# A change to a kernel

A Trainium2 kernel in Tile for eight cores. Each change is traced through the code before it is run; then its result is given, and at the end why.

## The inputs

From the reference program:

~~~python
kernel_name = 'mk_macaron_d2_jaxref_r8_421d48'
~~~

The reference program's inputs, by name, type and shape, before any split over the cores:

~~~text
L0_attn_hidden_states: bfloat16 [4, 512, 256]
L0_attn_q_w: bfloat16 [256, 256]
L0_attn_q_b: bfloat16 [256]
L0_attn_k_w: bfloat16 [256, 256]
L0_attn_k_b: bfloat16 [256]
L0_attn_v_w: bfloat16 [256, 256]
L0_attn_v_b: bfloat16 [256]
L0_attn_o_w: bfloat16 [256, 256]
L0_attn_o_b: bfloat16 [256]
L0_ffn_router_w: bfloat16 [32, 256]
L0_ffn_gate_w: bfloat16 [32, 96, 256]
L0_ffn_up_w: bfloat16 [32, 96, 256]
L0_ffn_down_w: bfloat16 [32, 256, 96]
L1_attn_D_param: bfloat16 [256]
L1_attn_log_dt: bfloat16 [256]
L1_attn_A_real_log: bfloat16 [256, 8]
L1_attn_A_imag: bfloat16 [256, 8]
L1_attn_C_re: bfloat16 [256, 8]
L1_attn_C_im: bfloat16 [256, 8]
L1_ffn_gate_w: bfloat16 [8, 256]
L1_ffn_shared_wg: bfloat16 [352, 256]
L1_ffn_shared_wu: bfloat16 [352, 256]
L1_ffn_shared_wd: bfloat16 [256, 352]
L1_ffn_exp_wg: bfloat16 [8, 176, 256]
L1_ffn_exp_wu: bfloat16 [8, 176, 256]
L1_ffn_exp_wd: bfloat16 [8, 256, 176]
~~~

## The kernel

This version passes the check below.

~~~python
import numpy as np
import ml_dtypes
from concourse import mybir
from concourse.masks import make_identity
AX = ("core_a", "core_b", "hbm")
BF = mybir.dt.bfloat16
HF = mybir.dt.float16
F32 = mybir.dt.float32
ACT = mybir.ActivationFunctionType
OP = mybir.AluOpType
GROUPS = [list(range(8))]
def input_shard_spec():
    return {
        "L0_attn_hidden_states": (None, AX, None),
        "L0_attn_q_w": (AX, None),
        "L0_attn_k_w": (AX, None),
        "L0_attn_v_w": (AX, None),
        "L0_attn_o_w": (AX, None),
        "L0_ffn_gate_w": (AX, None, None),
        "L0_ffn_up_w": (AX, None, None),
        "L0_ffn_down_w": (AX, None, None),
        "L1_ffn_shared_wg": (AX, None),
        "L1_ffn_shared_wu": (AX, None),
        "L1_ffn_shared_wd": (None, AX),
        "L1_ffn_exp_wg": (AX, None, None),
        "L1_ffn_exp_wu": (AX, None, None),
        "L1_ffn_exp_wd": (AX, None, None),
    }
def kernel(tc, ins, outs):
    from contextlib import ExitStack
    with ExitStack() as es:
        build(tc, ins, outs, es)
class Op:
    def __init__(self, eng, cost, fn, lat, table, takes, bias):
        self.eng, self.cost, self.fn, self.lat = eng, cost, fn, lat
        self.table, self.takes, self.bias = table, takes, bias
        self.deps, self.users = [], []
        self.path = 0.0
        self.locks = None
        self.delay = 0.0
        self.end = None
class Slots:
    def __init__(self, n):
        self.free = [0.0] * n
class Plan:
    LAT = {"PE": 0.2, "ACT": 0.19, "DVE": 0.13, "POOL": 0.1, "DQ": 0.35, "SP": 0.0, "IN": 0.0}
    def __init__(self):
        self.ops = []
        self.writers, self.readers = {}, {}
        self.slot_users = {}
        self.bias = 0.0
    def op(self, eng, cost, fn=None, r=(), w=(), table=None, takes=None, after=(), lat=None, bias=None):
        o = Op(eng, cost, fn, self.LAT[eng] if lat is None else lat, table, takes, self.bias if bias is None else bias)
        deps = set(after)
        for k in r:
            deps.update(self.writers.get(k, ()))
        for k in w:
            deps.update(self.writers.get(k, ()))
            deps.update(self.readers.get(k, ()))
        for k in r:
            self.readers.setdefault(k, []).append(o)
        for k in w:
            self.writers[k] = [o]
            self.readers[k] = []
        for k in (*r, *w):
            if k in self.slot_users:
                self.slot_users[k].append(o)
        if takes is not None:
            self.slot_users[takes[1]] = [o]
        o.deps = list(deps)
        for d in deps:
            d.users.append(o)
        self.ops.append(o)
        return o
    def schedule(self):
        for o in reversed(self.ops):
            o.path = o.cost + max((u.path + o.lat for u in o.users), default=0.0)
        for o in self.ops:
            o.prio = o.path + o.bias
        left = {o: len(o.deps) for o in self.ops}
        avail = [o for o in self.ops if not o.deps]
        free = {}
        table, lock = None, None
        held = {k: list(v) for k, v in self.slot_users.items()}
        holder = {}
        order = []
        while avail:
            best = None
            per = {}
            for o in avail:
                t = 0.0
                for d in o.deps:
                    t = max(t, d.end + (d.lat if d.eng != o.eng or o.eng not in ("PE", "DQ") else 0.0))
                t += o.delay
                if o.takes is not None:
                    f = min(o.takes[0].free)
                    if f == float("inf"):
                        continue
                    t = max(t, f)
                if lock is not None and o.table == "silu":
                    continue
                ready = t
                if o.table is not None and o.table != table:
                    ready = t - 1.283
                st = max(free.get(o.eng, 0.0), ready)
                per.setdefault(o.eng, []).append((st, t, o))
            for e, c in per.items():
                t0 = min(x[0] for x in c)
                win = 0.12 if e != "PE" else 0.06
                st, t, o = max((x for x in c if x[0] <= t0 + (0.3 if x[2].prio > 2000 else win)), key=lambda x: x[2].prio)
                while True:
                    fits = [x for x in c if x[0] < st - 1e-6 and x[0] + x[2].cost <= st + 0.02 and (x[2].table is None or x[2].table == table)]
                    if not fits:
                        break
                    st, t, o = max(fits, key=lambda x: x[2].prio)
                if best is None or st < best[0]:
                    best = (st, t, o)
            assert best is not None, "the plan holds every slot"
            st, t, o = best
            avail.remove(o)
            if o.table is not None:
                if o.table != table:
                    st += 1.283
                    table = o.table
                st = max(st, t)
            if o.locks is not None:
                lock = o.locks or None
            o.start = st
            o.end = st + o.cost
            free[o.eng] = o.end
            if o.takes is not None:
                slots, key = o.takes
                i = slots.free.index(min(slots.free))
                slots.free[i] = float("inf")
                holder[key] = (slots, i)
            for key in list(holder):
                h = held[key]
                if o in h:
                    h.remove(o)
                    if not h:
                        slots, i = holder.pop(key)
                        slots.free[i] = max(u.end + u.lat for u in self.slot_users[key])
            order.append(o)
            for u in o.users:
                left[u] -= 1
                if not left[u]:
                    avail.append(u)
        assert len(order) == len(self.ops)
        order.sort(key=lambda o: o.start)
        return order
class Buf:
    def __init__(self, make):
        self.make, self.tile = (make, None) if callable(make) else (None, make)
    def __getitem__(self, i):
        if self.tile is None:
            self.tile = self.make()
        return self.tile[i]
def build(tc, ins, outs, es):
    nc = tc.nc
    V, S, P, T, SY = nc.vector, nc.scalar, nc.gpsimd, nc.tensor, nc.sync
    es.enter_context(tc.manual_schedule())
    const = es.enter_context(tc.sbuf_pool(name="const", bufs=1))
    work = es.enter_context(tc.sbuf_pool(name="work", bufs=6))
    pg_pool = es.enter_context(tc.psum_pool(name="pg", bufs=2))
    pu_pool = es.enter_context(tc.psum_pool(name="pu", bufs=2))
    px_pool = es.enter_context(tc.psum_pool(name="px", bufs=1))
    pm_pool = es.enter_context(tc.psum_pool(name="pm", bufs=2))
    slots = {"pg": Slots(2), "pu": Slots(2), "pm": Slots(2), "sg": Slots(8), "h1": Slots(8), "h": Slots(12)}
    pools = {"pg": pg_pool, "pu": pu_pool, "pm": pm_pool, "sg": work, "h1": work, "h": work}
    plan = Plan()
    plan.bias = 5000.0
    op = plan.op
    uid = [0]
    def st(shape, dt, name=None):
        uid[0] += 1
        return Buf(const.tile(list(shape), dt, name=f"{name or 't'}_{uid[0]}"))
    def rot(kind, shape, dt):
        b = Buf(lambda: pools[kind].tile(list(shape), dt, name=kind, **({"bufs": len(slots[kind].free)} if pools[kind] is work else {})))
        return b, (slots[kind], b)
    gn = st([128, 3, 256], BF, "gn")
    un = st([128, 3, 256], BF, "un")
    xin = st([128, 2, 256], BF, "xin")
    dn = st([128, 2, 4, 96], BF, "dn")
    rn = st([40, 256], BF, "rn")
    sel = st([128, 8, 128], HF, "sel")
    an = st([128, 256], BF, "an")
    bias = st([128, 4, 256], BF, "bias")
    gn1 = st([128, 2, 2, 256], BF, "gn1")
    dn1 = st([128, 2, 220], BF, "dn1")
    cst = st([128, 38], BF, "cst")
    sv = st([128, 2, 2], BF, "sv")
    sm = st([128, 4, 2, 8], BF, "sm")
    sel_np = (np.arange(32)[:, None] == (np.arange(1024) // 32)[None, :]).astype(np.float16)
    sel_d = nc.inline_tensor(sel_np, name="sel")
    cst_np = np.zeros((128, 38), np.float32)
    pp = np.arange(128)
    cst_np[:, 0:32] = (pp[:, None] % 32 // 16 == np.arange(32)[None, :] // 16)
    cst_np[:, 32:34] = (pp[:, None] % 32 // 16 == np.arange(2)[None, :])
    cst_np[:, 34:38] = (pp[:, None] // 32 == np.arange(4)[None, :])
    cst_d = nc.inline_tensor(cst_np.astype(ml_dtypes.bfloat16), name="cst")
    gsr = ins["L0_ffn_gate_w"][:, :, :].flatten_outer_dims().rearrange("(p c) h -> p c h", p=128)
    usr = ins["L0_ffn_up_w"][:, :, :].flatten_outer_dims().rearrange("(p c) h -> p c h", p=128)
    SY.dma_start(out=xin[:], in_=ins["L0_attn_hidden_states"][:, :, :].flatten_outer_dims().rearrange("(s p) h -> p s h", s=2))
    S.dma_start(out=gn[:, 0], in_=gsr[:, 0])
    SY.dma_start(out=un[:, 0], in_=usr[:, 0])
    S.dma_start(out=gn[:, 1:3], in_=gsr[:, 1:3])
    SY.dma_start(out=un[:, 1:3], in_=usr[:, 1:3])
    SY.dma_start(out=rn[0:32, :], in_=ins["L0_ffn_router_w"][:, :])
    SY.dma_start(out=rn[32:40, :], in_=ins["L1_ffn_gate_w"][:, :])
    idb_t = st([128, 128], BF, "idb")
    make_identity(nc, idb_t[:])
    idb = idb_t[:]
    idh = st([128, 128], HF, "idh")
    V.tensor_copy(out=idh[:], in_=idb)
    warm = st([128, 1], F32, "warm")
    V.memset(warm[:], 0.0)
    S.activation(out=warm[:], in_=warm[:], func=ACT.Silu)
    V.memset(sel[:].rearrange("p r c -> p (r c)"), 0.0)
    SY.dma_start(out=sel[0:32].rearrange("p r c -> p (r c)"), in_=sel_d[:, :])
    negh = st([128, 1], F32, "negh")
    P.memset(negh[:], -0.5)
    idc = st([128, 128], BF, "idc")
    V.tensor_scalar(out=idc[:], in0=idb, scalar1=1.0 / 64, scalar2=None, op0=OP.mult)
    wpad = []
    for s in range(2):
        wq = st([128, 128], HF, "wpad")
        P.memset(wq[:], 0.0)
        wpad.append(wq)
    onesrow = st([128, 128], BF, "onesrow")
    P.memset(onesrow[:], 0.0)
    P.memset(onesrow[0:33, :], 1.0)
    minus1 = st([128, 1], F32, "minus1")
    smallrow = st([128, 128], BF, "smallrow")
    P.memset(smallrow[:], 0.0)
    P.memset(smallrow[0:1, :], 1.0 / 64)
    P.memset(bias[:], 0.0)
    vxs, bds = [], []
    for s in range(2):
        vx = st([128, 2, 8, 34], BF, "vx")
        for b in range(2):
            V.memset(vx[:, b].rearrange("p g c -> p (g c)"), 0.0)
            V.memset(vx[64 * b:64 * b + 64, b, :, 32:34], 1.0)
        vxs.append(vx)
        bd = st([128, 4, 4, 32], BF, "bd")
        bds.append(bd)
    convb = st([128, 2, 448], HF, "convb")
    P.memset(convb[:, :, 0:192], 0.0)
    def load_rest():
        SY.dma_start(out=dn[:, 0], in_=ins["L0_ffn_down_w"][:, 0:128, :].rearrange("e h i -> h e i"))
        SY.dma_start(out=dn[:, 1], in_=ins["L0_ffn_down_w"][:, 128:256, :].rearrange("e h i -> h e i"))
        for j, nm in enumerate(("q", "k", "v", "o")):
            SY.dma_start(out=an[32 * j:32 * j + 32, :], in_=ins[f"L0_attn_{nm}_w"][:, :])
        for j, nm in enumerate(("q", "k", "v", "o")):
            SY.dma_start(out=bias[0:1, j, :], in_=ins[f"L0_attn_{nm}_b"][:].unsqueeze(0))
        SY.dma_start(out=cst[:], in_=cst_d[:, :])
        for j, nm in enumerate(("g", "u")):
            ew = ins[f"L1_ffn_exp_w{nm}"]
            SY.dma_start(out=gn1[:, j, 0, :], in_=ew[0, 0:128, :])
            SY.dma_start(out=gn1[0:48, j, 1, :], in_=ew[0, 128:176, :])
            SY.dma_start(out=gn1[48:92, j, 1, :], in_=ins[f"L1_ffn_shared_w{nm}"][:, :])
        SY.dma_start(out=dn1[:, :, 0:176], in_=ins["L1_ffn_exp_wd"][0].rearrange("(k p) i -> p k i", p=128))
        SY.dma_start(out=dn1[:, :, 176:220], in_=ins["L1_ffn_shared_wd"][:, :].rearrange("(k p) i -> p k i", p=128))
        SY.dma_start(out=sv[:, 0, :], in_=ins["L1_attn_log_dt"][:].rearrange("(k p) -> p k", p=128))
        SY.dma_start(out=sv[:, 1, :], in_=ins["L1_attn_D_param"][:].rearrange("(k p) -> p k", p=128))
        for j, nm in enumerate(("A_real_log", "A_imag", "C_re", "C_im")):
            SY.dma_start(out=sm[:, j], in_=ins[f"L1_attn_{nm}"][:, :].rearrange("(k p) n -> p k n", p=128))
    for i, (key, at) in enumerate((("x", 11.1), ("gn0", 11.4), ("un0", 11.9), ("gn", 12.4), ("rn", 13.0), ("sel", 14.0), ("later", 16.3), ("an", 23.6),
                                   ("bias", 23.7), ("cst", 28.3), ("gn1", 30.5), ("dn1", 31.2), ("sm", 33.5))):
        plan.writers[key] = [op("IN", 0.0, lat=at, bias=1000.0 - i)]
    qw = st([128, 2, 256], BF, "qw")
    g1p = st([128, 2, 2, 14, 128], BF, "g1p")
    gu_all = [st([128, 8, 2, 2, 128], BF, "gu_all") for b in range(3)]
    d_all = [st([128, 8, 256], BF, "d_all") for b in range(3)]
    a_all = st([128, 8, 2, 128], BF, "a_all")
    g1_all = st([128, 8, 2, 2, 220], BF, "g1_all")
    d1_all = st([128, 13, 256], BF, "d1_all")
    d1_last = st([96, 256], BF, "d1_last")
    kvas = [st([128, 8, 136], BF, "kva") for s in range(2)]
    evs = [st([128, 8, 256], BF, "ev") for s in range(2)]
    gu_s = [st([128, 2, 2, 128], BF, "gu_s") for b in range(3)]
    d_s = [st([128, 256], BF, "d_s") for b in range(3)]
    a_s = st([128, 2, 128], BF, "a_s")
    g1_s = st([128, 2, 2, 220], BF, "g1_s")
    d1_t = st([128, 2, 256], BF, "d1_t")
    d1_s = st([16, 14, 256], BF, "d1_s")
    rT = st([128, 2, 40], BF, "rT")
    everything = [*gu_all, *d_all, a_all, g1_all, d1_all, d1_last, *kvas, *evs]
    cc = es.enter_context(tc.collective(replica_groups=GROUPS, shared_outs=[t[:] for t in everything], sems=len(everything) + 5))
    sems = list(cc.sems)
    last_send = [None]
    last_dq = []
    def send(key, src_keys, full, out, src, us, pat="R p f -> S p R f", in_order=True, part=None):
        sem = sems.pop(0)
        def go():
            inc = cc.remote_dma_broadcast_einops(out, src() if callable(src) else src, remote_sem=sem, repeat=pat)
            cc.wait_inc(sem, inc, acquire=[full[:] if part is None else part])
        t = op("POOL", 0.06, go, r=src_keys, lat=0.45, after=[last_send[0]] if in_order and last_send[0] else [])
        last_send[0] = t
        q = op("DQ", us, None, w=[key], after=[t, *last_dq])
        last_dq[:] = [q]
        return q
    def transpose_send(kind, key, parts, width, eng, dst, dst_key, cost, dt=BF, pes=0.06):
        shape, fill, src_keys = parts
        b, takes = rot(kind, shape, dt)
        op("PE", pes * width, lambda: fill(b), r=src_keys, w=[b], takes=takes)
        f = V.tensor_copy if eng == "DVE" else S.copy
        op(eng, cost, lambda: f(out=dst, in_=b[:]), r=[b], w=[dst_key])
    def fill_gu(c):
        def f(b):
            for j, src in enumerate((gn, un)):
                for k in range(2):
                    T.transpose(b[:][:, j, k, :], src[:, c, 128 * k:128 * k + 128], idb)
        return f
    def fill_d(c):
        def f(b):
            for k in range(2):
                T.transpose(b[:][:, k, :], dn[:, k].rearrange("p e (i b) -> p b (e i)", b=3)[:, c], idb)
        return f
    def gu(c):
        transpose_send("pg", None, ([128, 2, 2, 128], fill_gu(c), ["gn" if c else "gn0"]), 4, "DVE", gu_s[c][:], f"gu_s{c}", 0.331, pes=0.12)
        send(f"gu{c}", [f"gu_s{c}"] + ["later"] * (c == 2), gu_all[c], gu_all[c][:].rearrange("p r a k c -> p r (a k c)"), gu_s[c][:].rearrange("p a k c -> p (a k c)"), 2.913)
    def dw(c):
        transpose_send("pm", None, ([128, 2, 128], fill_d(c), ["dn"]), 2, "ACT", d_s[c][:].rearrange("p (k h) -> p k h", k=2), f"d_s{c}", 0.264, pes=0.12)
        send(f"d{c}", [f"d_s{c}"], d_all[c], d_all[c][:], d_s[c][:], 1.456)
    def fill_gu0(src):
        def f(b):
            for k in range(2):
                T.transpose(b[:][:, k, :], src[:, 0, 128 * k:128 * k + 128], idb)
        return f
    for j, (nm, src) in enumerate((("gn0", gn), ("un0", un))):
        transpose_send("pg", None, ([128, 2, 128], fill_gu0(src), [nm]), 2, "DVE", gu_s[0][:, j], f"gu_s0{j}", 0.2, pes=0.12)
        send(f"gu0{j}", [f"gu_s0{j}"], gu_all[0], gu_all[0][:, :, j].rearrange("p r k c -> p r (k c)"), gu_s[0][:, j].rearrange("p k c -> p (k c)"), 1.456, part=gu_all[0][:, :, j])
    op("DVE", 0.06, lambda: V.memset(dn[:, :, 0, 0:1], 0.0), r=["gu_s01"], w=["dn_go"])
    pd, tkd = rot("pu", [128, 4, 128], F32)
    def spin():
        for i in range(4):
            T.matmul(pd[:][:, i, :], lhsT=idb, rhs=idb, start=True, stop=True)
    op("PE", 0.43, spin, r=["un0"], w=[pd], takes=tkd)
    ld = op("SP", 1.0, load_rest, r=["dn_go"])
    last_dq[:] = [op("DQ", 1.1, None, w=["dn"], after=[ld, *last_dq], lat=1.0)]
    plan.bias = 2900.0
    gu(1)
    gu(2)
    dw(0)
    dw(1)
    dw(2)
    def fill_r(b):
        for k in range(2):
            T.transpose(b[:][:, k, :], rn[:, 128 * k:128 * k + 128], idb[0:40, 0:40])
    plan.bias = 2900.0
    transpose_send("pm", None, ([128, 2, 40], fill_r, ["rn"]), 2, "DVE", rT[:], "rT", 0.106)
    def fill_a(b):
        for k in range(2):
            T.transpose(b[:][:, k, :], an[:, 128 * k:128 * k + 128], idb)
    transpose_send("pm", None, ([128, 2, 128], fill_a, ["an"]), 2, "ACT", a_s[:], "a_s", 0.264)
    send("a", ["a_s"], a_all, a_all[:].rearrange("p r k c -> p r (k c)"), a_s[:].rearrange("p k c -> p (k c)"), 1.456)
    op("POOL", 0.55, lambda: P.tensor_copy(out=qw[:].rearrange("p k (r c) -> p k r c", r=8), in_=a_all[:, :, :, 0:32].rearrange("p r k c -> p k r c")), r=["a"], w=["qw"])
    plan.bias = 950.0
    def fill_g1(j):
        def f(b):
            for k in range(2):
                T.transpose(b[:][:, k, 0:128], gn1[:, j, 0, 128 * k:128 * k + 128], idb)
                T.transpose(b[:][:, k, 128:220], gn1[0:92, j, 1, 128 * k:128 * k + 128], idb[0:92, 0:92])
        return f
    for j in range(2):
        transpose_send("pm", None, ([128, 2, 220], fill_g1(j), ["gn1"]), 4, "ACT", g1_s[:, j], f"g1_s{j}", 0.418)
    b_d1, tk = rot("pm", [128, 2, 256], BF)
    def fill_d1():
        for k in range(2):
            T.transpose(b_d1[:][:, 0, 128 * k:128 * k + 128], dn1[:, k, 0:128], idb)
            T.transpose(b_d1[:][0:92, 1, 128 * k:128 * k + 128], dn1[:, k, 128:220], idb)
    def copy_d1():
        S.copy(out=d1_t[:, 0, :], in_=b_d1[:][:, 0, :])
        S.copy(out=d1_t[0:92, 1, :], in_=b_d1[:][0:92, 1, :])
    def dma_d1():
        for b in range(14):
            m = 16 if b < 13 else 12
            q = 16 * (b % 8)
            SY.dma_start(out=d1_s[0:m, b, :], in_=d1_t[q:q + m, b // 8, :])
    op("PE", 0.25, fill_d1, r=["dn1"], w=[b_d1], takes=tk)
    op("ACT", 0.53, copy_d1, r=[b_d1], w=["d1_t"])
    op("SP", 7.0, dma_d1, r=["d1_t"], w=["d1_s"], lat=3.0)
    def arrange(j, k, b0, b1):
        def f():
            P.tensor_copy(
                out=g1p[:, j, k, b0:b1, :].rearrange("p b (r c) -> p b r c", r=8),
                in_=g1_all[:, :, j, k, 16 * b0:16 * b1].rearrange("p r (b c) -> p b r c", b=b1 - b0))
        return f
    def arrange_last(j, k):
        def f():
            P.tensor_copy(out=g1p[:, j, k, 13, 0:96].rearrange("p (r c) -> p r c", r=8), in_=g1_all[:, :, j, k, 208:220])
        return f
    def send_d1(after):
        last_send[0] = after
        send("d1", ["d1_s"], d1_all, d1_all[:].rearrange("p b h -> p (b h)"), d1_s[:, 0:13, :].rearrange("p b h -> p (b h)"), 2.367, pat="R p f -> S (R p) f")
        send("d1l", ["d1_s"], d1_last, d1_last[:], d1_s[0:12, 13, :], 0.137, pat="R p f -> S (R p) f")
    def arrange_all(after):
        for b0, b1 in ((11, 13), (0, 4), (4, 8), (8, 11)):
            for j in range(2):
                for k in range(2):
                    op("POOL", 0.06 + 0.125 * (b1 - b0), arrange(j, k, b0, b1), r=["g1"], after=[after], w=[("g1p", j, k, b0)])
                    if b0 == 11:
                        op("POOL", 0.2, arrange_last(j, k), r=["g1"], after=[after], w=[("g1p", j, k, 13)])
    smf, svf = st((128, 4, 2, 8), F32), st((128, 2, 2), F32)
    dt_, ar, re, er = st((128, 2), F32), st((128, 2, 8), F32), st((128, 2, 8), F32), st((128, 2, 8), F32)
    ang, rnd, cs, z = (st((128, 2, 2, 8), F32) for _ in range(4))
    nr, t1, t2, c1, c2, mr, mi, q1, q2, inv = (st((128, 2, 8), F32) for _ in range(10))
    wr, wi, taps = st((128, 4, 2, 8), F32), st((128, 4, 2, 8), F32), st((128, 4, 2), F32)
    diag = st([128, 4, 2, 128], HF, "diag")
    MAGIC = 12582912.0
    PI = 3.1415925
    dtb = dt_[:].unsqueeze(2).to_broadcast([128, 2, 8])
    def tt(o, a, b, f):
        P.tensor_tensor(out=o, in0=a, in1=b, op=f)
    def ts(o, a, s1, s2, f0, f1):
        P.tensor_scalar(out=o, in0=a, scalar1=s1, scalar2=s2, op0=f0, op1=f1)
    def pool(cost, *fs, r=(), w=(), after=()):
        def go():
            for f in fs:
                f()
        return op("POOL", cost, go, r=["tapq", *r], w=["tapq", *w], after=after)
    op("POOL", 0.35, lambda: (P.tensor_copy(out=smf[:], in_=sm[:]), P.tensor_copy(out=svf[:], in_=sv[:])), r=["sm"], w=["smf"])
    def exps_a():
        S.activation(out=dt_[:], in_=svf[:, 0, :], func=ACT.Exp)
        S.activation(out=ar[:], in_=smf[:, 0], func=ACT.Exp)
    def exps_b():
        S.activation(out=er[:], in_=re[:], func=ACT.Exp, scale=-1.0)
    ai, cr, ci = smf[:, 1], smf[:, 2], smf[:, 3]
    def cmul(orr, oi, a_r, a_i, b_r, b_i):
        pool(0.55, lambda: tt(t1[:], a_r, b_r, OP.mult), lambda: tt(t2[:], a_i, b_i, OP.mult))
        pool(0.55, lambda: tt(orr, t1[:], t2[:], OP.subtract), lambda: tt(t1[:], a_r, b_i, OP.mult))
        pool(0.55, lambda: tt(t2[:], a_i, b_r, OP.mult), lambda: tt(oi, t1[:], t2[:], OP.add))
    def tap_ops(after):
        plan.bias = 0.0
        pool(0.5, lambda: tt(ang[:, 1], smf[:, 1], dtb, OP.mult),
             lambda: ts(ang[:, 0], ang[:, 1], float(np.pi / 2), 0.0, OP.add, OP.add), r=["exps_a"], after=[after])
        pool(0.5, lambda: ts(rnd[:], ang[:], float(1 / (2 * np.pi)), MAGIC, OP.mult, OP.add),
             lambda: ts(rnd[:], rnd[:], -MAGIC, float(-2 * np.pi), OP.add, OP.mult))
        pool(0.6, lambda: tt(ang[:], ang[:], rnd[:], OP.add), lambda: ts(ang[:], ang[:], PI, -PI, OP.min, OP.max))
        op("ACT", 0.12, lambda: S.activation(out=cs[:], in_=ang[:], func=ACT.Sin), r=["tapq"], w=["sin"], table="silu")
        pool(0.5, lambda: tt(z[:], cs[:], er[:].unsqueeze(1).to_broadcast([128, 2, 2, 8]), OP.mult),
             lambda: ts(nr[:], z[:, 0], -1.0, 0.0, OP.add, OP.add), r=["sin", "exps_b"])
        cmul(c1[:], c2[:], cr, ci, nr[:], z[:, 1])
        pool(0.4, lambda: ts(mr[:], ar[:], -1.0, 0.0, OP.mult, OP.add), lambda: ts(mi[:], ai, -1.0, 0.0, OP.mult, OP.add))
        cmul(q1[:], q2[:], c1[:], c2[:], mr[:], mi[:])
        pool(0.6, lambda: tt(t1[:], ar[:], ar[:], OP.mult), lambda: tt(t2[:], ai, ai, OP.mult), lambda: tt(t1[:], t1[:], t2[:], OP.add))
        op("DVE", 0.17, lambda: V.reciprocal(out=inv[:], in_=t1[:]), r=["tapq"], w=["inv"])
        pool(0.4, lambda: tt(wr[:, 0], q1[:], inv[:], OP.mult), lambda: tt(wi[:, 0], q2[:], inv[:], OP.mult), r=["inv"])
        for j in range(3):
            cmul(wr[:, j + 1], wi[:, j + 1], wr[:, j], wi[:, j], z[:, 0], z[:, 1])
        def total():
            V.tensor_reduce(out=taps[:], in_=wr[:], axis=mybir.AxisListType.X, op=OP.add)
            V.tensor_scalar(out=taps[:], in0=taps[:], scalar1=2.0 / 64, scalar2=None, op0=OP.mult)
            V.scalar_tensor_tensor(out=taps[:, 0, :], in0=svf[:, 1, :], scalar=1.0 / 64, in1=taps[:, 0, :], op0=OP.mult, op1=OP.add)
        op("DVE", 0.6, total, r=["tapq"], w=["taps"])
        for j in range(4):
            for k in range(2):
                def mk(j=j, k=k):
                    P.tensor_scalar(out=diag[:, j, k, :], in0=idh[:], scalar1=taps[:, j, k:k + 1], scalar2=0.0, op0=OP.mult, op1=OP.add)
                op("POOL", 0.34, mk, r=["taps"], w=[("diag", j, k)])
        plan.bias = chain_bias(1)
    phase = [0]
    stats = [None, None]
    normed = [None, None]
    def chain_bias(s):
        return 3000.0 - 500.0 * s
    xp = [Buf(px_pool.tile([128, 256], F32, name=f"xp{s}")) for s in range(2)]
    x = [(xin[:, 0, :], "x", 1.0), (xin[:, 1, :], "x", 1.0)]
    def accumulate(s, lhsT, rhs, start=False):
        T.matmul(xp[s][:], lhsT=lhsT, rhs=rhs, start=start, stop=True, skip_group_check=True)
    def residual(s):
        x[s] = (xp[s][:], xp[s], 1.0 / 64)
    def layernorm_T(s, dst, dst_key, eng="ACT"):
        xa, xk, scale = x[s]
        s6, mv, ve, rs = st([128, 6], F32), st([128, 2], F32), st([128, 1], F32), st([128, 1], F32)
        xn = st([128, 256], HF, "xn")
        op("DVE", 0.335, lambda: V.bn_stats(out=s6[:], in_=xa), r=[xk], w=[s6])
        op("DVE", 0.075, lambda: V.bn_aggr(out=mv[:], in_=s6[:]), r=[s6], w=[mv])
        op("DVE", 0.069, lambda: V.tensor_scalar(out=ve[:], in0=mv[:, 1:2], scalar1=1e-5 * scale * scale, scalar2=None, op0=OP.add), r=[mv], w=[ve])
        stats[s] = op("POOL", 0.505, lambda: P.tensor_tensor(out=rs[:], in0=ve[:], in1=negh[:], op=OP.pow), r=[ve], w=[rs])
        normed[s] = op("DVE", 0.323 if xk == "x" else 0.45, lambda: V.tensor_scalar(out=xn[:], in0=xa, scalar1=mv[:, 0:1], scalar2=rs[:], op0=OP.subtract, op1=OP.mult), r=[xk, mv, rs], w=[xn])
        b, takes = rot("pm", [128, 2, 128], HF)
        def tr():
            for k in range(2):
                T.transpose(b[:][:, k, :], xn[:, 128 * k:128 * k + 128], idh[:])
        op("PE", 0.13, tr, r=[xn], w=[b], takes=takes)
        if eng == "ACT":
            op("ACT", 0.264, lambda: S.copy(out=dst, in_=b[:]), r=[b], w=[dst_key])
        else:
            op("DVE", 0.2, lambda: V.tensor_copy(out=dst, in_=b[:]), r=[b], w=[dst_key])
    def norm(s, eng="ACT"):
        xT = st([128, 2, 128], HF, "xT")
        layernorm_T(s, xT[:], xT, eng)
        return xT
    def router(xT, n0, n):
        b, takes = rot("pm", [128, n], F32)
        def mm():
            for k in range(2):
                T.matmul(b[:], lhsT=xT[:, k, :], rhs=rT[:, k, n0:n0 + n], start=k == 0, stop=k == 1)
        op("PE", 0.06, mm, r=[xT, "rT"], w=[b], takes=takes)
        l = st([128, n], F32, "l")
        op("DVE", 0.09, lambda: V.tensor_copy(out=l[:], in_=b[:]), r=[b], w=[l])
        return l
    def route0(s, xT):
        pl = router(xT, 0, 32)
        m8, nb, sm_ = st([128, 8], F32), st([128, 1], F32), st([128, 1], F32)
        th, dd, ee, em = (st([128, 32], F32) for _ in range(4))
        op("DVE", 0.1, lambda: V.max(out=m8[:], in_=pl[:]), r=[pl], w=[m8])
        op("DVE", 0.07, lambda: V.tensor_scalar(out=nb[:], in0=m8[:, 0:1], scalar1=-0.5, scalar2=None, op0=OP.mult), r=[m8], w=[nb])
        op("ACT", 0.171, lambda: S.activation(out=th[:], in_=pl[:], func=ACT.Tanh, bias=nb[:], scale=0.5), r=[pl, nb], w=[th])
        op("DVE", 0.085, lambda: V.tensor_scalar(out=dd[:], in0=th[:], scalar1=-1.0, scalar2=1.0, op0=OP.mult, op1=OP.add), r=[th], w=[dd])
        op("DVE", 0.269, lambda: V.reciprocal(out=dd[:], in_=dd[:]), r=[dd], w=[dd])
        op("DVE", 0.102, lambda: V.scalar_tensor_tensor(out=ee[:], in0=th[:], scalar=1.0, in1=dd[:], op0=OP.add, op1=OP.mult), r=[th, dd], w=[ee])
        op("DVE", 0.163, lambda: V.scalar_tensor_tensor(out=em[:], in0=pl[:], scalar=m8[:, 3:4], in1=ee[:], op0=OP.is_ge, op1=OP.mult, accum_out=sm_[:]), r=[pl, m8, ee], w=[em])
        op("DVE", 0.075, lambda: V.reciprocal(out=sm_[:], in_=sm_[:]), r=[em], w=[sm_])
        w = wpad[s]
        op("DVE", 0.146, lambda: V.tensor_scalar(out=w[:, 0:32], in0=em[:], scalar1=sm_[:], scalar2=None, op0=OP.mult), r=[em, sm_], w=[w])
        b, takes = rot("pm", [128, 128], HF)
        wT = st([128, 128], HF, "wT")
        op("PE", 0.06, lambda: T.transpose(b[:], w[:], idh[:]), r=[w], w=[b], takes=takes)
        op("DVE", 0.131, lambda: V.tensor_copy(out=wT[:], in_=b[:]), r=[b], w=[wT])
        wb = st([128, 8, 128], HF, "wb")
        for hf in range(2):
            def half(hf=hf):
                pw, takes = rot("pm", [128, 4, 128], F32)
                def mm():
                    for r in range(4):
                        T.matmul(pw[:][:, r, :], lhsT=sel[:, 4 * hf + r, :], rhs=wT[:], start=True, stop=True)
                op("PE", 0.25, mm, r=[wT, "sel"], w=[pw], takes=takes)
                op("ACT", 0.478, lambda: S.copy(out=wb[:, 4 * hf:4 * hf + 4, :], in_=pw[:]), r=[pw], w=[(wb, hf)])
            half()
        return wb
    def ffn0(s):
        xT = norm(s, "DVE" if phase[0] == 4 else "ACT")
        plan.bias = 1500.0 - 100.0 * s
        wb = route0(s, xT)
        plan.bias = 1000.0 - 100.0 * phase[0]
        for g in range(6):
            def group(g=g, b=g // 2, hf=g % 2):
                pg, tg = rot("pg", [128, 4, 128], F32)
                pu, tu = rot("pu", [128, 4, 128], F32)
                sg, ts_ = rot("sg", [128, 4, 128], HF)
                h1, t1_ = rot("h1", [128, 4, 128], HF)
                h, th_ = rot("h", [128, 4, 128], HF)
                def mm(pd, j):
                    def f():
                        for r in range(4):
                            for k in range(2):
                                T.matmul(pd[:][:, r, :], lhsT=gu_all[b][:, 4 * hf + r, j, k, :], rhs=xT[:, k, :], start=k == 0, stop=k == 1)
                    return f
                def down():
                    for r in range(4):
                        accumulate(s, h[:][:, r, :], d_all[b][:, 4 * hf + r, :])
                op("PE", 0.53, mm(pg, 0), r=[xT, f"gu{b}" if b else "gu00"], w=[pg], takes=tg)
                op("ACT", 0.478, lambda: S.activation(out=sg[:], in_=pg[:], func=ACT.Silu), r=[pg], w=[sg], takes=ts_, table="silu")
                op("PE", 0.53, mm(pu, 1), r=[xT, f"gu{b}" if b else "gu01"], w=[pu], takes=tu)
                op("DVE", 0.602, lambda: V.scalar_tensor_tensor(out=h1[:], in0=sg[:], scalar=1.0 / 128, in1=pu[:], op0=OP.mult, op1=OP.mult), r=[sg, pu], w=[h1], takes=t1_)
                op("DVE", 0.335, lambda: V.tensor_tensor(out=h[:], in0=h1[:], in1=wb[:, 4 * hf:4 * hf + 4, :], op=OP.mult), r=[h1, (wb, hf)], w=[h], takes=th_)
                op("PE", 0.53, down, r=[h, f"d{b}"], w=[xp[s]])
            group()
        plan.bias = chain_bias(s)
        residual(s)
    def ffn1(s, last=False):
        xT = norm(s, "DVE" if last and s else "ACT")
        plan.bias = 1500.0 - 100.0 * s
        pl = router(xT, 32, 8)
        m8, sm_, th, em = st([128, 8], F32), st([128, 1], F32), st([128, 8], F32), st([128, 8], F32)
        w = st([128, 8, 16], HF, "w1")
        wb = st([128, 128], HF, "wb1")
        op("DVE", 0.08, lambda: V.max(out=m8[:], in_=pl[:]), r=[pl], w=[m8])
        op("ACT", 0.12, lambda: S.activation(out=th[:], in_=pl[:], func=ACT.Tanh, scale=0.5), r=[pl], w=[th])
        op("DVE", 0.07, lambda: V.tensor_scalar(out=th[:], in0=th[:], scalar1=1.0, scalar2=None, op0=OP.add), r=[th], w=[th])
        op("DVE", 0.14, lambda: V.scalar_tensor_tensor(out=em[:], in0=pl[:], scalar=m8[:, 1:2], in1=th[:], op0=OP.is_ge, op1=OP.mult, accum_out=sm_[:]), r=[pl, m8, th], w=[em])
        op("DVE", 0.07, lambda: V.tensor_scalar(out=sm_[:], in0=sm_[:], scalar1=2e-20, scalar2=None, op0=OP.add), r=[em], w=[sm_])
        op("DVE", 0.075, lambda: V.reciprocal(out=sm_[:], in_=sm_[:]), r=[sm_], w=[sm_])
        op("DVE", 0.2, lambda: V.tensor_scalar(out=w[:], in0=em[:].unsqueeze(2).to_broadcast([128, 8, 16]), scalar1=sm_[:], scalar2=2.5, op0=OP.mult, op1=OP.mult), r=[em, sm_], w=[w])
        pw, takes = rot("pm", [128, 128], HF)
        op("PE", 0.06, lambda: T.transpose(pw[:], w[:].rearrange("p e c -> p (e c)"), idh[:]), r=[w], w=[pw], takes=takes)
        op("DVE", 0.131, lambda: V.tensor_copy(out=wb[:], in_=pw[:]), r=[pw], w=[wb])
        plan.bias = 1000.0 - 100.0 * phase[0]
        for b0, nb in ((11, 3), (0, 4), (4, 4), (8, 3)):
            def group(b0=b0, nb=nb):
                pg, tg = rot("pg", [128, 4, 128], F32)
                pu, tu = rot("pu", [128, 4, 128], F32)
                sg, ts_ = rot("sg", [128, 4, 128], HF)
                h1, t1_ = rot("h1", [128, 4, 128], HF)
                parts = [(128, 0, nb)] if b0 != 11 else [(128, 0, 2), (96, 2, 3)]
                def mm(pd, j):
                    def f():
                        for c in range(nb):
                            b = b0 + c
                            m = 16 if b < 13 else 12
                            for k in range(2):
                                T.matmul(pd[:][0:8 * m, c, :], lhsT=g1p[:, j, k, b, 0:8 * m], rhs=xT[:, k, :], start=k == 0, stop=k == 1)
                    return f
                def silu():
                    for np_, c0, c1_ in parts:
                        S.activation(out=sg[:][0:np_, c0:c1_, :], in_=pg[:][0:np_, c0:c1_, :], func=ACT.Silu)
                def mul():
                    for np_, c0, c1_ in parts:
                        V.scalar_tensor_tensor(out=h1[:][0:np_, c0:c1_, :], in0=sg[:][0:np_, c0:c1_, :], scalar=1.0 / 128, in1=pu[:][0:np_, c0:c1_, :], op0=OP.mult, op1=OP.mult)
                keys = lambda j: [("g1p", j, k, b0) for k in range(2)] + ([("g1p", j, k, 13) for k in range(2)] if b0 == 11 else [])
                op("PE", 0.133 * nb, mm(pg, 0), r=[xT, *keys(0)], w=[pg], takes=tg)
                op("ACT", 0.06 + 0.105 * nb, silu, r=[pg], w=[sg], takes=ts_, table="silu")
                op("PE", 0.133 * nb, mm(pu, 1), r=[xT, *keys(1)], w=[pu], takes=tu)
                op("DVE", 0.07 + 0.133 * nb, mul, r=[sg, pu], w=[h1], takes=t1_)
                if b0 != 11:
                    h, th_ = rot("h", [128, 4, 128], HF)
                    op("DVE", 0.07 + 0.067 * nb, lambda: V.tensor_tensor(out=h[:][:, 0:nb, :], in0=h1[:][:, 0:nb, :], in1=wb[:].unsqueeze(1).to_broadcast([128, nb, 128]), op=OP.mult), r=[h1, wb], w=[h], takes=th_)
                else:
                    h = h1
                def down():
                    for c in range(nb):
                        b = b0 + c
                        if b < 13:
                            accumulate(s, h[:][:, c, :], d1_all[:, b, :])
                        else:
                            accumulate(s, h[:][0:96, c, :], d1_last[:])
                op("PE", 0.133 * nb, down, r=[h, "d1", "d1l"], w=[xp[s]])
            group()
        plan.bias = chain_bias(s)
        residual(s)
    def ones():
        V.memset(bias[32:33, 0:2, :], 1.0)
        V.memset(minus1[:], -1.0)
    def attn(s):
        if s == 0:
            op("DVE", 0.5, ones, r=["gu1"], w=["ones"], bias=0.0)
        xT = norm(s, "DVE")
        vx = vxs[s]
        pk, tk = rot("pm", [128, 256], F32)
        pv, tv = rot("pm", [128, 256], F32)
        pq, tq = rot("pu", [128, 256], F32)
        def k_bias():
            T.matmul(pk[:], lhsT=onesrow[:], rhs=bias[:, 1, :], start=True, stop=False)
        def k_mm():
            for k in range(2):
                T.matmul(pk[:], lhsT=xT[:, k, :], rhs=a_all[:, :, k, 32:64], start=False, stop=k == 1)
        def v_mm():
            T.matmul(pv[:], lhsT=onesrow[:], rhs=bias[:, 2, :], start=True, stop=False)
            for k in range(2):
                T.matmul(pv[:], lhsT=xT[:, k, :], rhs=a_all[:, :, k, 64:96], start=False, stop=k == 1)
        def q_bias():
            T.matmul(pq[:][:, 0:128], lhsT=bias[:, 0, 0:128], rhs=onesrow[:], start=True, stop=False)
        def q_mm():
            for m in range(2):
                o = pq[:][:, 128 * m:128 * m + 128]
                if m:
                    T.matmul(o, lhsT=bias[:, 0, 128 * m:128 * m + 128], rhs=onesrow[:], start=True, stop=False)
                for k in range(2):
                    T.matmul(o, lhsT=qw[:, k, 128 * m:128 * m + 128], rhs=xT[:, k, :], start=False, stop=k == 1)
        ek, kt, eq = st([128, 256], BF, "ek"), st([128, 256], BF, "kt"), st([128, 256], BF, "eq")
        qt = st([128, 2, 128], BF, "qt")
        op("PE", 0.15, k_bias, r=["bias", "ones"], w=[pk], takes=tk, after=[stats[s]])
        q0 = op("PE", 0.07, q_bias, r=["bias", "ones"], w=[pq], takes=tq, after=[stats[s]])
        pre = op("ACT", 0.1, lambda: S.activation(out=warm[:], in_=warm[:], func=ACT.Exp), w=["warm"], table="exp", after=[normed[s], q0])
        pre.locks = "exp"
        pre.delay = 0.8
        op("PE", 0.3, k_mm, r=[xT, "a"], w=[pk])
        def exps():
            S.activation(out=ek[:], in_=pk[:], func=ACT.Exp, bias=minus1[:])
        def v_fin():
            for b in range(2):
                sl = slice(64 * b, 64 * b + 64)
                S.copy(out=vx[sl, b, :, 0:32], in_=pv[:][sl, :].rearrange("p (g c) -> p g c", g=8))
        def exps_q():
            S.activation(out=eq[:], in_=pq[:], func=ACT.Exp, bias=minus1[:])
            (exps_b if s else exps_a)()
        op("ACT", 0.264, exps, r=[pk], w=[ek], table="exp", after=[pre])
        op("PE", 0.4, v_mm, r=[xT, "a", "bias"], w=[pv], takes=tv)
        op("PE", 0.33, q_mm, r=[xT, "qw", "bias"], w=[pq])
        ov = op("ACT", 0.53, v_fin, r=[pv], w=[vx])
        op("ACT", 0.264 + (0.1 if s else 0.2), exps_q, r=[pq, "smf"] + (["re"] if s else []), w=[eq, "exps_b" if s else "exps_a"], table="exp", after=[pre]).locks = ""
        if s == 0:
            op("POOL", 0.17, lambda: tt(re[:], ar[:], dtb, OP.mult), r=["exps_a"], w=["re"])
        def kfin():
            V.scalar_tensor_tensor(out=kt[:], in0=pk[:], scalar=1.0, in1=ek[:], op0=OP.max, op1=OP.min)
        def qfin():
            V.scalar_tensor_tensor(out=qt[:].rearrange("p m t -> p (m t)"), in0=pq[:], scalar=1.0, in1=eq[:], op0=OP.max, op1=OP.min)
        op("DVE", 0.335, kfin, r=[ek, pk], w=[kt])
        op("DVE", 0.335, qfin, r=[eq, pq], w=[qt])
        kvp = st([128, 4, 34], BF, "kvp")
        pkv, tkv = rot("pm", [128, 4, 34], F32)
        def kv_mm():
            for b in range(2):
                for m in range(2):
                    for g in range(4):
                        T.matmul(pkv[:][32 * g:32 * g + 32, 2 * b + m, :], lhsT=kt[:, 128 * m + 32 * g:128 * m + 32 * g + 32], rhs=vx[:, b, 4 * m + g, :], start=True, stop=True)
        op("PE", 0.25, kv_mm, r=[kt, vx], w=[pkv], takes=tkv)
        op("DVE", 0.21, lambda: V.tensor_tensor(out=kvp[:], in0=pkv[:], in1=cst[:, 0:34].unsqueeze(1).to_broadcast([128, 4, 34]), op=OP.mult), r=[pkv, "cst"], w=[kvp])
        kva = kvas[s]
        send(kva, [kvp], kva, kva[:], kvp[:].rearrange("p a c -> p (a c)"), 0.751, in_order=False)
        if s == 0:
            plan.bias = 950.0
            send("g1", ["g1_s0", "g1_s1"], g1_all, g1_all[:].rearrange("p r a k c -> p r (a k c)"), g1_s[:].rearrange("p a k c -> p (a k c)"), 5.006)
            plan.bias = chain_bias(s)
        else:
            plan.bias = 700.0
            kv_sent = last_send[0]
            send_d1(kv_sent)
            arrange_all(kv_sent)
            tap_ops(kv_sent)
        ps, tps = rot("pm", [128, 4, 34], F32)
        bd = bds[s]
        def total():
            for r in range(8):
                T.matmul(ps[:].rearrange("p a c -> p (a c)"), lhsT=idb, rhs=kva[:, r, :], start=r == 0, stop=r == 7)
        bz = st([128, 4, 4, 2], BF, "bz")
        gm = cst[:, 34:38].unsqueeze(1).unsqueeze(3)
        def spread_z():
            V.tensor_tensor(out=bz[:], in0=ps[:][:, :, 32:34].unsqueeze(2).to_broadcast([128, 4, 4, 2]), in1=gm.to_broadcast([128, 4, 4, 2]), op=OP.mult)
        def spread():
            V.tensor_tensor(out=bd[:], in0=ps[:][:, :, 0:32].unsqueeze(2).to_broadcast([128, 4, 4, 32]), in1=gm.to_broadcast([128, 4, 4, 32]), op=OP.mult)
        op("PE", 0.55, total, r=[kva], w=[ps], takes=tps)
        op("DVE", 0.1, spread_z, r=[ps, "cst"], w=[bz])
        op("DVE", 0.6, spread, r=[ps, "cst", bz], w=[bd])
        pz, tpz = rot("pm", [128, 2, 8], F32)
        pn, tpn = rot("pm", [128, 2, 4, 32], F32)
        rz = st([128, 8, 2], F32)
        at = st([128, 2, 128], BF, "at")
        atT = st([128, 2, 128], BF, "atT")
        def denom():
            for m in range(2):
                for b in range(2):
                    T.matmul(pz[:][64 * b:64 * b + 64, m], lhsT=qt[:, m, 64 * b:64 * b + 64], rhs=bz[:, 2 * b + m].rearrange("p g c -> p (g c)"), start=True, stop=True)
        def numer():
            for m in range(2):
                for b in range(2):
                    T.matmul(pn[:][64 * b:64 * b + 64, m].rearrange("p g c -> p (g c)"), lhsT=qt[:, m, 64 * b:64 * b + 64], rhs=bd[:, 2 * b + m].rearrange("p g c -> p (g c)"), start=True, stop=True)
        op("PE", 0.07, denom, r=[qt, bz], w=[pz], takes=tpz)
        op("DVE", 0.081, lambda: V.tensor_scalar(out=rz[:], in0=pz[:].rearrange("p m (g c) -> p (m g) c", g=4), scalar1=1e-6, scalar2=64.0, op0=OP.add, op1=OP.mult), r=[pz], w=[rz])
        op("DVE", 0.169, lambda: V.reciprocal(out=rz[:], in_=rz[:]), r=[rz], w=[rz])
        op("PE", 0.15, numer, r=[qt, bd], w=[pn], takes=tpn)
        op("DVE", 0.335, lambda: V.tensor_tensor(
            out=at[:].rearrange("p m (g h e) -> p (m g) h e", g=4, h=2),
            in0=pn[:].rearrange("p m g (h e) -> p (m g) h e", h=2),
            in1=rz[:].unsqueeze(3).to_broadcast([128, 8, 2, 16]), op=OP.mult), r=[pn, rz], w=[at])
        pt, tpt = rot("pm", [128, 2, 128], BF)
        def tr():
            for m in range(2):
                T.transpose(pt[:][:, m, :], at[:, m, :], idb)
        op("PE", 0.13, tr, r=[at], w=[pt], takes=tpt)
        op("DVE", 0.2, lambda: V.tensor_copy(out=atT[:], in_=pt[:]), r=[pt], w=[atT])
        def out_bias():
            accumulate(s, smallrow[:], bias[:, 3, :])
        def out_mm():
            for m in range(2):
                accumulate(s, atT[:, m, :], a_all[:, :, m, 96:128])
        op("PE", 0.15, out_bias, r=["bias", at], w=[xp[s]])
        op("PE", 0.3, out_mm, r=[atT, "a"], w=[xp[s]])
        residual(s)
    def conv(s):
        layernorm_T(s, convb[:, :, 192 + 128 * s:320 + 128 * s], ("convb", s), "DVE" if s else "ACT")
        nj = 2 + 2 * s
        def mm():
            for k in range(2):
                for j in range(nj):
                    o = 192 + 128 * s - 64 * j
                    T.matmul(xp[s][:, 128 * k:128 * k + 128], lhsT=convb[:, k, o:o + 128], rhs=diag[:, j, k, :], start=False, stop=True, skip_group_check=True)
        op("PE", 0.133 * nj, mm, r=[("convb", q) for q in range(s + 1)] + [("diag", j, k) for j in range(nj) for k in range(2)], w=[xp[s]])
        residual(s)
    def gather(s):
        ev = evs[s]
        xo = st([128, 256], BF, "xo")
        op("DVE", 0.335, lambda: V.tensor_scalar(out=xo[:], in0=xp[s][:], scalar1=64.0, scalar2=None, op0=OP.mult), r=[xp[s]], w=[xo])
        n = 32 if s else 64
        for b in range(128 // n):
            def piece(b=b):
                sl = slice(n * b, n * b + n)
                q = n * b % 64
                dst = outs[0][2 * s + n * b // 64].rearrange("(r s) h -> s r h", r=8)[q:q + n]
                send((ev, b), [xo], ev, ev[sl], xo[sl, :], 0.728 * n / 64, in_order=False, part=ev[sl])
                op("SP", 0.5, lambda: SY.dma_start(out=dst, in_=ev[sl]), r=[(ev, b)], lat=3.0)
            piece()
    plan.bias = 2000.0
    for s in range(2):
        op("PE", 0.12, lambda s=s: accumulate(s, idc[:], xin[:, s, :], True), r=["x"], w=[xp[s]])
    gens = (ffn0, attn, ffn0, ffn1, conv, lambda s: ffn1(s, True), gather)
    for i, layer in enumerate(gens):
        for s in range(2):
            plan.bias = chain_bias(s)
            phase[0] = 2 * i + s
            n0 = len(plan.ops)
            layer(s)
            for o in plan.ops[n0:]: o.tag = (i, s)
    def keep_clock(gap):
        kind = next((k for k in ("pm", "pg", "pu") if held[k] == 0), None)
        if kind is None:
            return
        t = pools[kind].tile([128, 4, 128], F32, name=kind)
        for i in range(int(0.55 * gap / 0.06)):
            T.matmul(t[:, i % 4, :], lhsT=idb, rhs=idb, start=True, stop=True)
    order = plan.schedule()
    held = {"pg": 0, "pu": 0, "pm": 0}
    kinds = {id(v): k for k, v in slots.items()}
    left, bufs_of = {}, {}
    for key, users in plan.slot_users.items():
        left[key] = len(users)
        for o in users:
            bufs_of.setdefault(o, []).append(key)
    t = pg_pool.tile([128, 4, 128], F32, name="pg")
    for i in range(18):
        T.matmul(t[:, i % 4, :], lhsT=idb, rhs=idb, start=True, stop=True)
    busy = 11.3
    for o in order:
        if o.eng == "PE":
            if o.start - busy > 0.6:
                keep_clock(o.start - busy)
            busy = o.end
        if o.takes is not None and kinds[id(o.takes[0])] in held:
            held[kinds[id(o.takes[0])]] += 1
            o.takes[1].kind = kinds[id(o.takes[0])]
        if o.fn is not None:
            n0 = nc.next_id()
            o.fn()
            n1 = nc.next_id()
            rd = max([d.end + (d.lat if d.eng != o.eng or o.eng not in ("PE", "DQ") else 0.0) for d in o.deps] or [0])
            print("PLAN %.2f %.2f rdy %.2f %-4s" % (o.start, o.end, rd, o.eng), "%d.%d" % getattr(o, "tag", (9, 9)), round(o.prio), o.table, o.fn.__name__ if o.fn else "", o.fn.__code__.co_firstlineno if o.fn else "", n0, n1)
        for key in bufs_of.get(o, ()):
            left[key] -= 1
            if not left[key] and getattr(key, "kind", None):
                held[key.kind] -= 1
~~~

## The check

Each version is built for the chip and then run in the instruction-level simulator with its race detector on. The run must end, and the outputs must be finite and agree with the reference within bounds. A version can fail by a data race, a semaphore race, a deadlock, NaN or inf, wrong values, a read of memory that it has not written, or a refusal by the build. The simulator fills memory that was never written with NaN and refuses most reads of bytes that still belong to an earlier tile. Tile gives a tile its slot at its first write; tiles of one tag take their slots in the order in which the code first writes them, while other ready work may be reordered; a deadlock over slots is found when the kernel is built.

## Change 1, to the kernel above

~~~diff
--- before.py
+++ after.py
@@ -236,10 +236,8 @@
     P.memset(bias[:], 0.0)
     vxs, bds = [], []
     for s in range(2):
-        vx = st([128, 2, 8, 34], BF, "vx")
-        for b in range(2):
-            V.memset(vx[:, b].rearrange("p g c -> p (g c)"), 0.0)
-            V.memset(vx[64 * b:64 * b + 64, b, :, 32:34], 1.0)
+        vx = st([128, 8, 34], BF, "vx")
+        V.memset(vx[:, :, 32:34], 1.0)
         vxs.append(vx)
         bd = st([128, 4, 4, 32], BF, "bd")
         bds.append(bd)
@@ -660,16 +658,14 @@
         def exps():
             S.activation(out=ek[:], in_=pk[:], func=ACT.Exp, bias=minus1[:])
         def v_fin():
-            for b in range(2):
-                sl = slice(64 * b, 64 * b + 64)
-                S.copy(out=vx[sl, b, :, 0:32], in_=pv[:][sl, :].rearrange("p (g c) -> p g c", g=8))
+            S.copy(out=vx[:, :, 0:32], in_=pv[:].rearrange("p (g c) -> p g c", g=8))
         def exps_q():
             S.activation(out=eq[:], in_=pq[:], func=ACT.Exp, bias=minus1[:])
             (exps_b if s else exps_a)()
         op("ACT", 0.264, exps, r=[pk], w=[ek], table="exp", after=[pre])
         op("PE", 0.4, v_mm, r=[xT, "a", "bias"], w=[pv], takes=tv)
         op("PE", 0.33, q_mm, r=[xT, "qw", "bias"], w=[pq])
-        ov = op("ACT", 0.53, v_fin, r=[pv], w=[vx])
+        ov = op("ACT", 0.264, v_fin, r=[pv], w=[vx])
         op("ACT", 0.264 + (0.1 if s else 0.2), exps_q, r=[pq, "smf"] + (["re"] if s else []), w=[eq, "exps_b" if s else "exps_a"], table="exp", after=[pre]).locks = ""
         if s == 0:
             op("POOL", 0.17, lambda: tt(re[:], ar[:], dtb, OP.mult), r=["exps_a"], w=["re"])
@@ -685,7 +681,7 @@
             for b in range(2):
                 for m in range(2):
                     for g in range(4):
-                        T.matmul(pkv[:][32 * g:32 * g + 32, 2 * b + m, :], lhsT=kt[:, 128 * m + 32 * g:128 * m + 32 * g + 32], rhs=vx[:, b, 4 * m + g, :], start=True, stop=True)
+                        T.matmul(pkv[:][32 * g:32 * g + 32, 2 * b + m, :], lhsT=kt[64 * b:64 * b + 64, 128 * m + 32 * g:128 * m + 32 * g + 32], rhs=vx[64 * b:64 * b + 64, 4 * m + g, :], tile_position=(64 * b, 32 * g), start=True, stop=True)
         op("PE", 0.25, kv_mm, r=[kt, vx], w=[pkv], takes=tkv)
         op("DVE", 0.21, lambda: V.tensor_tensor(out=kvp[:], in0=pkv[:], in1=cst[:, 0:34].unsqueeze(1).to_broadcast([128, 4, 34]), op=OP.mult), r=[pkv, "cst"], w=[kvp])
         kva = kvas[s]
~~~

### Trace

1. The diff, hunk by hunk.
 - Setup loop: `vx` shrinks from `[128, 2, 8, 34]` to `[128, 8, 34]` bf16. The zero fill and the two half-partition memsets become one `V.memset(vx[:, :, 32:34], 1.0)`.
 - `v_fin`: two half-partition copies become one 128-partition copy from `pv` into `vx[:, :, 0:32]`.
 - `ov`: its planned cost falls from 0.53 to 0.264.
 - `kv_mm`: the operands become 64-partition slices of `kt` and `vx`, with `tile_position=(64 * b, 32 * g)`. The output slice in `pkv` (tag "pm") keeps its shape and place.

2. Setup, bytes of `vx`. Is every byte written before the matmul reads it? A group row has 34 elements. Columns 32 and 33 of all eight groups get 1.0 on all 128 partitions from the memset. Columns 0 to 31 get data only from `v_fin`. The sole reader is `kv_mm`, declared with `r=[kt, vx]`, while `v_fin` declares `w=[vx]`; the plan therefore emits `v_fin` first, and Tile adds the semaphore between ScalarE and TensorE for the overlapping region. The two writers together cover 32 + 2 = 34 columns, so nothing unwritten is read.

3. `v_fin` shapes. `pv` is `[128, 256]` fp32, viewed as `p 8 32`; the destination `vx[:, :, 0:32]` is also `128 x 8 x 32`, with a step of 34 between groups. ScalarE reads PSUM and writes bf16 to SBUF, which is legal. `pv` is written by `v_mm`, keyed `w=[pv]`, and `v_fin` reads that key. SBUF use falls by 8 * 34 * 2 = 544 bytes per partition for each `s`, so space is no concern.

4. Do the values stay the same? Before, for b=0, `vx[:, 0]` was zero on partitions 64 to 127, so a 128-row contraction gave the sum over tokens 0 to 63. Now the contraction runs over partitions 0 to 63 directly. For b=1 it runs over 64 to 127. The ones in columns 32:34 give the same sum of keys. The index moves from `vx[:, b, 4 * m + g, :]` to `vx[64b:64b+64, 4 * m + g, :]`, the same group. Taken as arithmetic, the results agree.

5. Operand legality in `kv_mm`. First trip b=0, m=0, g=0: `lhsT=kt[0:64, 0:32]`, `rhs=vx[0:64, 0, :]`, output partitions 0:32, position (0, 0). Middle trip b=0, m=1, g=3: `kt[0:64, 224:256]`, `vx[0:64, 7, :]`, output partitions 96:128, column block 1, position (0, 96). Last trip b=1, m=1, g=3: `kt[64:128, 224:256]`, `vx[64:128, 7, :]`, output partitions 96:128, block 3, position (64, 96). The Trainium skill's TensorE page asks that the row of the tile position follow the operands' start partition and the column follow the output's start partition, at multiples of 32. Row 64 matches partition 64, and column 32g matches the output. Both operands start on the same partition. The build has no printed reason to refuse.

6. Accumulation bits. Every matmul has `start=True, stop=True`. Block `2 * b + m` occupies 34 fp32 columns, so each of the 16 outputs names its own quadrant and columns, and no output is accumulated into later. Clearing the written-bits of a bank and quadrant leaves the data alone, so the earlier blocks remain readable.

7. Which matmuls can be in the array together? `pkv` is `[128, 4, 34]` fp32, 4 * 34 * 4 = 544 bytes, so all 16 outputs lie in one 2 KiB bank. Before the change every matmul used all 128 rows from row 0, so there was a single row tile and only the columns differed. Now the b=0 matmuls occupy rows 0 to 63 and the b=1 matmuls rows 64 to 127. These are two disjoint row tiles, which can run concurrently in the array.

8. Is that pair of writes ordered by anything? The order is eight matmuls at row 0, then eight at row 64. Matmul 7 (b=0, m=1, g=3) writes columns 34:68 on partitions 96:128. Matmul 8 (b=1, m=0, g=0) writes columns 68:102 on partitions 0:32, in the same bank. Matmul 11 (b=1, m=0, g=3) writes the same quadrant as matmul 7; matmul 8 likewise meets matmul 4 (b=0, m=1, g=0) in quadrant 0. All sit in one closure on the same engine, so no semaphore lies between them, and queue order is all Tile supplies for two TensorE instructions. The Trainium skill's PSUM page says that different row tiles may not access one PSUM bank at the same time, that software must synchronise them, and that such writes into one bank and quadrant raise the collision error on the chip. Ordered completion of matmuls does not remove the overlap of their streaming.

9. Could a different bank or another engine's instruction separate the halves? `2 * b + m` only moves along the free dimension of the one `pkv` tile, by 2 * 34 * 4 = 272 bytes for b=1, so the bank never changes. No instruction of another engine is emitted between b=0 and b=1. The suspicion stands, and it occurs in both `attn(0)` and `attn(1)`.

10. Do other places already mix row tiles in one bank? The down step with `h[:][0:96, c, :]` and the transposes of `rn` (40 rows) and of `gn1[0:92, ...]` all start at row 0 and share rows with their neighbours, so they cannot run beside a full-row matmul. `denom` and `numer` split only output partitions, which are column tiles. Nothing printed uses two disjoint row tiles in one bank, so the passing kernel gives no cover here.

11. Timing of the plan. A cheaper `ov` may move the emission order, but every edge remains: `pv` to `v_fin`, `vx` to `kv_mm`, `pkv` to the masked multiply. Slot use of "pm" has the same takers and readers, so no new slot cycle is visible.

12. Weighing. Coverage, values, shapes and slots all hold. The one fault is that matmuls of row tile 0 and row tile 64 write the single bank of `pkv` with nothing to order them. Whether the overlap is flagged rests on the detector treating it as a bank conflict; the bank sharing itself is fixed by the code on every schedule. The forecast is a race report on PSUM in the first `attn` layer's `kv_mm`.

Verdict before the run: it fails with a data race (chance of passing: 23 in 100).

### Result

The version failed with a data race.

~~~text
concourse.bass_interp.WorkerRaceCondition: Worker process crashed during simulation: 2 (exit code 1), 3 (exit code 1), 4 (exit code 1), 5 (exit code 1), 6 (exit code 1), 7 (exit code 1)
Worker 2 raised bass_rust.PsumBankConflict: PSUM bank conflict (core 1): PE WRITE(pm_1232) and the earlier PE WRITE(pm_1232) both use PSUM bank 7, partitions 0-31, and nothing orders them: the earlier instruction is PE instruction #622 and engine PE is only synchronized with PE instructions through #586. PSUM collision: two Tensor Engine matmuls from different row tiles (stationary operands at SBUF partitions 0 and 64, tiling mode 64x32) write the same PSUM bank quadrant (partitions 0-31 and 0-31) without ordering. The PE array runs different row tiles of one tiling mode concurrently; on trn2  [cut]
Prior Instruction I-1237 :  PE Matmult out=[dt.float32@pm_1232_set+34:[[136, 32], [1, 34]]] in=[dt.bfloat16@vx_24_162_set+136:[[272, 64], [1, 34]], dt.bfloat16@kt_119_265_set+128:[[256, 64], [1, 32]]] start_tensor_calc=True stop_tensor_calc=True tile_size=(64, 32) tile_position=(0, 0) ldweights=False  layer=timed_kernel
Current Instruction I-1241 :  PE Matmult out=[dt.float32@pm_1232_set+68:[[136, 32], [1, 34]]] in=[dt.bfloat16@vx_24_162_set+17408:[[272, 64], [1, 34]], dt.bfloat16@kt_119_265_set+16384:[[256, 64], [1, 32]]] start_tensor_calc=True stop_tensor_calc=True tile_size=(64, 32) tile_position=(64, 0) ldweights=False  layer=timed_kernel
Prior Instruction Traceback:
File "kernel.py", line 32, in kernel
build(tc, ins, outs, es)
File "kernel.py", line 811, in build
o.fn()
File "kernel.py", line 684, in kv_mm
T.matmul(pkv[:][32 * g:32 * g + 32, 2 * b + m, :], lhsT=kt[64 * b:64 * b + 64, 128 * m + 32 * g:128 * m + 32 * g + 32], rhs=vx[64 * b:64 * b + 64, 4 * m + g, :], tile_position=(64 * b, 32
~~~

## Trying a fix

Step 8 found it: I-1237 (`pm_1232` offset 34, row 0) is matmul 4 and I-1241 (offset 68, row 64) is matmul 8, both in bank 7, partitions 0-31. Each row half needs its own PSUM tile; a "pm" tile per `b` supplies that and keeps the smaller `vx`.

~~~diff
--- before.py
+++ after.py
@@ -677,14 +677,16 @@
         op("DVE", 0.335, qfin, r=[eq, pq], w=[qt])
         kvp = st([128, 4, 34], BF, "kvp")
-        pkv, tkv = rot("pm", [128, 4, 34], F32)
-        def kv_mm():
-            for b in range(2):
+        def kv_half(b):
+            pkv, tkv = rot("pm", [128, 2, 34], F32)
+            def kv_mm():
                 for m in range(2):
                     for g in range(4):
-                        T.matmul(pkv[:][32 * g:32 * g + 32, 2 * b + m, :], lhsT=kt[64 * b:64 * b + 64, 128 * m + 32 * g:128 * m + 32 * g + 32], rhs=vx[64 * b:64 * b + 64, 4 * m + g, :], tile_position=(64 * b, 32 * g), start=True, stop=True)
-        op("PE", 0.25, kv_mm, r=[kt, vx], w=[pkv], takes=tkv)
-        op("DVE", 0.21, lambda: V.tensor_tensor(out=kvp[:], in0=pkv[:], in1=cst[:, 0:34].unsqueeze(1).to_broadcast([128, 4, 34]), op=OP.mult), r=[pkv, "cst"], w=[kvp])
+                        T.matmul(pkv[:][32 * g:32 * g + 32, m, :], lhsT=kt[64 * b:64 * b + 64, 128 * m + 32 * g:128 * m + 32 * g + 32], rhs=vx[64 * b:64 * b + 64, 4 * m + g, :], tile_position=(64 * b, 32 * g), start=True, stop=True)
+            op("PE", 0.125, kv_mm, r=[kt, vx], w=[pkv], takes=tkv)
+            op("DVE", 0.14, lambda: V.tensor_tensor(out=kvp[:, 2 * b:2 * b + 2, :], in0=pkv[:], in1=cst[:, 0:34].unsqueeze(1).to_broadcast([128, 2, 34]), op=OP.mult), r=[pkv, "cst"], w=[(kvp, b)])
+        for b in range(2):
+            kv_half(b)
         kva = kvas[s]
-        send(kva, [kvp], kva, kva[:], kvp[:].rearrange("p a c -> p (a c)"), 0.751, in_order=False)
+        send(kva, [(kvp, 0), (kvp, 1)], kva, kva[:], kvp[:].rearrange("p a c -> p (a c)"), 0.751, in_order=False)
         if s == 0:
             plan.bias = 950.0
~~~

Two live tiles occupy different banks; if the second reuses the first one's slot, it waits for the DVE read that followed the first matmuls. Pool "pm" keeps two banks, so the total stays eight. The separate keys let each half release its slot without needing the other, and the send needs both. The remaining risk is a shifted plan order, which may expose a slot deadlock elsewhere; no new edge points to one. Chance of passing: 86 in 100.

The patched version passed the check.

The run confirms that a "pm" tile for each `b` removes the reported conflict and that no slot deadlock appeared; the patched version was not run on a chip. It cures the fault, with no check touched, and keeps the smaller `vx`, the single copy and the 64-row operands. It gives up the single masked multiply, now two. No other printed place needs mending.

## Why change 1 failed

The deciding rule is in the message and on the Trainium skill's PSUM page: different row tiles of one tiling mode run concurrently, may not write one bank quadrant together, and software must order them. In the passing kernel every `kv_mm` matmul contracted all 128 rows, with zeros in `vx`, so there was one row tile. A chip is exposed to the same hazard: that page records a collision error at 4 or more fp32 columns per matmul, and here there are 34.

The trace in hindsight. The forecast was right. Steps 7 and 8 decided it, and they hold; the reported pair is the one that step 8 names with "matmul 8 likewise meets matmul 4".

Step 12 left open whether the detector flags row tiles in one bank; the message settles that it does. Step 5's inference that the build would accept the operands is settled too, since simulation reached `kv_mm`. The failing `vx_24` is the first `vx` allocated, so the layer is `attn(0)`, as step 12 forecast. The patched version passed, so the parts of the change that it keeps hold no second fault that the check reports.

To carry over. When a matmul's contraction is cut from all 128 partitions into separate partition ranges, check that outputs from different row tiles of one tiling mode do not reach the same PSUM bank quadrant without a wait or an explicit drain; program order on the Tensor Engine does not separate them.
